# A change to a kernel

A Trainium2 kernel in raw Bass. Each change is traced through the code before it is run; then its result is given, and at the end why.

## The inputs

From the reference program:

~~~python
kernel_name = 'mk_adaln_d2_jaxref_r8_a43de1'
~~~

The reference program's inputs, by name, type and shape:

~~~text
L0_attn_x: float32 [8, 256, 256]
L0_attn_w_qkv: float32 [256, 6144]
L0_attn_w_out: float32 [2048, 256]
L0_ffn_lut: float32 [16]
L0_ffn_gate_idx: int32 [688, 256]
L0_ffn_up_idx: int32 [688, 256]
L0_ffn_down_idx: int32 [256, 688]
L0_c: float32 [8, 256]
L0_wmod: float32 [256, 1536]
L1_attn_Wqkv: float32 [256, 768]
L1_attn_Wproj: float32 [256, 256]
L1_attn_lambda_q1: float32 [8]
L1_attn_lambda_k1: float32 [8]
L1_attn_lambda_q2: float32 [8]
L1_attn_lambda_k2: float32 [8]
L1_ffn_gate_w: float32 [8, 256]
L1_ffn_w1: float32 [8, 352, 256]
L1_ffn_w2: float32 [8, 256, 176]
L1_c: float32 [8, 256]
L1_wmod: float32 [256, 1536]
~~~

## The kernel

This version passes the check below. Parts that the changes do not touch are left out, as marked.

~~~python
from contextlib import ExitStack
import concourse.bass as bass
from concourse import mybir
F32 = mybir.dt.float32
F32R = mybir.dt.float32r
I32 = mybir.dt.int32
ALU = mybir.AluOpType
ACT = mybir.ActivationFunctionType
AX = mybir.AxisListType.X
P = 128
B, T, C = 8, 256, 256
CC = C // P
TT = T // P
# ... lines 14 to 16 left out
FK = -(-INTER // P)
FP = FK * P
H1, D1 = 16, 8
SCALE1 = D1 ** -0.5
LAMBDA_INIT = 0.8 - 0.6 * 2.718281828459045 ** (-0.3)
EPS = 1e-5
# ... lines 23 to 28 stand in the diff
RING = 3
NEG = -(2.0 ** 100)
FLAT_B = 2 * CC * FP + FK * C
# ... lines 32 to 34 left out
def repeat(ap, axis, n):
    ap = ap.unsqueeze(axis)
    shape = list(ap.shape)
    shape[axis] = n
    return ap.broadcast_to(shape)
def program(nc, x_in, c_t0, c_t1, wmod0, wmod1, wqkv0, wout0, lut_b, ffn_idx, w_c, w_vp, lam_v, gatew, w_gu, w_d, out,
            phases=4):
    ctx = ExitStack()
    with ctx:
        def sb(name, shape, dt=F32):
            return ctx.enter_context(nc.sbuf_tensor(name, shape, dt))
        per, ahead = {}, {}
        def sem(name, events=1, head=0):
            made = ctx.enter_context(nc.semaphore(name))
            per[name], ahead[name] = events, head
            names[id(made)] = name
            return made
        def at(s, step, n=0):
            name = names[id(s)]
            return step * per[name] + (n + 1 + ahead[name])
        names = {}
        bank = [ctx.enter_context(nc.psum_tensor(f"bank{i}", [P, 512], F32)) for i in range(8)]
        tr_ps, y_ps = bank[6], bank[7]
# ... lines 58 to 60 left out
        ident = sb("ident", [P, P])
# ... lines 62 to 68 left out
        x_next = sb("x_next", [P, TT, C])
        xn = sb("xn", [P, TT, C])
        x_out = xn
        h_f = sb("h_f", [P, CC, T])
        y_t = sb("y_t", [P, CC, T])
# ... lines 74 to 77 left out
        mhalf = sb("mhalf", [P, 32])
# ... lines 79 to 88 left out
        low_q = sb("low_q", [P, 1])
        low_k = sb("low_k", [P, 1])
        lam_sb = sb("lam_sb", [P, 4, D1])
        lam_p = sb("lam_p", [P, 2, D1])
        lam_e = sb("lam_e", [P, 2])
        nlam = sb("nlam", [P, 1])
# ... lines 95 to 100 stand in the diff
        gw_sb = sb("gw_sb", [P, CC, E1])
        r_max = sb("r_max", [P, TT])
# ... lines 103 to 106 left out
        W = sb("W", [P, 32768], F32R)
        h = sb("h", [P, 2, CC, T], F32R)
        qk = sb("qk", [P, 2, 2, 2, T], F32R)
# ... lines 110 to 112 left out
        mask_r = sb("mask_r", [P, P], F32R)
        ident_r = sb("ident_r", [P, P], F32R)
# ... lines 115 to 122 left out
        WC = W[:, C0:C0 + 8192].rearrange("p (l m c n) -> p l m c n", l=2, m=4, c=CC)
        WVP = W[:, C0 + 8192:C0 + 10240].rearrange("p (l n) -> p l n", l=2)
        WV1 = WVP[:, :, 0:512].rearrange("p l (c n) -> p l c n", c=CC)
        WP1 = WVP[:, :, 512:1024].rearrange("p l (c n) -> p l c n", c=CC)
# ... lines 127 to 130 left out
        WDD = W[:, 0:2 * EK * C].rearrange("p (l n) -> p l n", l=2)
# ... lines 132 to 136 left out
        sg = work[:, 0:512].rearrange("p (s n) -> p s n", s=2)
        guf = work[:, 512:1024].rearrange("p (s n) -> p s n", s=2)
# ... lines 139 to 144 stand in the diff
        r_eq = work[:, 1408:1536].rearrange("p (t e j) -> p t e j", t=TT, e=E1)
        comb_r = qk[0:E1, 0, :, 0, :]
# ... lines 147 to 157 left out
        x_load = sem("x_load", 16, 16)
# ... lines 159 to 166 left out
        h_ok = sem("h_ok")
        y_full = sem("y_full")
        y_ev = sem("y_ev", 1, OFF)
        yt_full = sem("yt_full")
        x_moved = sem("x_moved", 1, OFF)
        gate_ok = sem("gate_ok")
        p_carrier = sem("p_carrier")
        carrier = sem("carrier")
# ... lines 175 to 201 left out
        qk_full, qk_hi, qk_lo = sem("qk_full", H0), sem("qk_hi", H0), sem("qk_lo", H0, OFF)
        s_full, s_max, s_exp = sem("s_full", H0), sem("s_max", H0), sem("s_exp", H0, OFF)
        s_rden, s_norm = sem("s_rden", H0), sem("s_norm", H0)
        pt_full, pt_hi, pt_lo = sem("pt_full", H0), sem("pt_hi", H0), sem("pt_lo", H0, OFF)
        o_full, o_hi, o_lo = sem("o_full", H0), sem("o_hi", H0), sem("o_lo", H0, OFF)
        v_full, v_hi, v_lo = sem("v_full", 8), sem("v_hi", 8), sem("v_lo", 8, OFF)
# ... lines 208 to 217 left out
        gu_full, gu_silu, gu_mul = sem("gu_full", FK), sem("gu_silu", FK), sem("gu_mul", FK, OFF)
        gu_hi, gu_lo, down_done = sem("gu_hi", FK), sem("gu_lo", FK, OFF), sem("down_done", FK - 1)
        eg_full, eg_silu, eg_up, eg_mul = sem("eg_full", EK), sem("eg_silu", EK), sem("eg_up", EK), sem("eg_mul", EK, OFF)
        eg_hi, eg_lo, edown = sem("eg_hi", EK), sem("eg_lo", EK, OFF), sem("edown", EK - 1)
        bc_full = sem("bc_full", EK)
        lg_full, lg_max, lg_exp, cb_ok, cbt_full, cb_hi, cb_lo = (
            sem("lg_full"), sem("lg_max"), sem("lg_exp"), sem("cb_ok"), sem("cbt_full"), sem("cb_hi"), sem("cb_lo", 1, OFF))
        dr_chain = sem("dr_chain", 7)
        v1_full, v1_ok = sem("v1_full"), sem("v1_ok", 1, OFF)
        c_full, c_hi, c_ok = sem("c_full", 8), sem("c_hi", 8), sem("c_ok", 8, OFF)
        e_full, e_max, e_exp, e_diff = sem("e_full", H1), sem("e_max", H1), sem("e_exp", H1, OFF), sem("e_diff", H1)
# ... lines 229 to 235 stand in the diff
            sp.sem_inc(x_load, 16)
            x9 = x_in.rearrange("(s t p) c -> s p t c", t=TT, p=P)
            sp.dma_start(x_cur[:, :, :], x9[0]).then_inc(x_first, 16)
            for n in range(N_A):
# ... lines 240 to 245 left out
                if n == RING:
                    sp.dma_start(x_next[:, :, :], x9[1]).then_inc(x_first, 16)
# ... lines 248 to 265 left out
        def _(pool):
# ... lines 267 to 273 left out
            def rstd_stage(s):
                pool.wait_ge(var_ok, at(var_ok, s))
                nc.gpsimd.tensor_tensor(rstd[:, :], ve[:, :], mhalf[:, 0:TT], ALU.pow).then_inc(rstd_ok, 1)
# ... lines 277 to 310 left out
            if phases > 1:
# ... lines 312 to 332 left out
                for b in range(B):
# ... lines 334 to 339 left out
                    if b in (0, 1):
                        for m in (2 * b, 2 * b + 1):
                            for c in range(CC):
                                src = repeat(q[:, m, c].rearrange("p (h d) -> p h d", d=D1), 2, 4)
                                hi = WC[:, 0, m, c].rearrange("p (h r d) -> p h r d", r=4, d=D1)
                                lo = WC[:, 1, m, c].rearrange("p (h r d) -> p h r d", r=4, d=D1)
# ... lines 346 to 360 left out
                        split_flat(n, WGU, k * PIECE, later[k][2], wd_ok)
                    rstd_stage(B + b + 1)
# ... lines 363 to 369 stand in the diff
                            link(nc.gpsimd.affine_select(out=flat[0:E1, 0:EI], in_=flat[0:E1, 0:EI], compare_op=cmp,
                                                         fill=0.0, base=base, pattern=[[sign, EI]],
                                                         channel_multiplier=-sign * I1))
                        link(nc.gpsimd.tensor_copy(sel, flat[0:E1, 0:EI]))
                    if 1 <= b <= 3:
                        lo = (b - 1) * PIECE
                        width = min(PIECE, EK * C - lo)
                        pool.dma_start(raw[:, b % 2, 0:width], w_d[:, lo:lo + width]).then_inc(idx_in, 16)
                        pool.wait_ge(idx_in, 16 * (B + b))
                        link(nc.gpsimd.tensor_copy(WDD[:, 0, lo:lo + width], raw[:, b % 2, 0:width]))
# ... lines 380 to 388 stand in the diff
        @block.scalar
        def _(act):
            act.sem_inc(s_exp, OFF)
            act.sem_inc(e_exp, OFF)
            act.sem_inc(t_ok, OFF)
            act.sem_inc(v1_ok, OFF)
            act.sem_inc(y_ev, OFF)
# ... lines 396 to 399 left out
            for n in range(N_MOD, N_A):
# ... lines 401 to 403 left out
                act.activation(wa(n, 0), slot(n, dim), ACT.Copy,
                               scale=SCALE0 if k < 12 and k % 3 == 0 else 1.0).then_inc(raw_hi, 1)
            def prep(s):
                act.wait_ge(xnt_full, at(xnt_full, s))
                act.wait_ge(mod_cp, at(mod_cp, s))
                for part in (h[:, 0], h_f):
                    for c in range(CC):
# ... lines 411 to 417 stand in the diff
                    last = nc.scalar.activation(y_t[:, c, :], y_ps[:, c * T:(c + 1) * T], ACT.Copy,
                                                scale=gate_now[:, c:c + 1])
                last.then_inc(y_ev, 1)
            prep(0)
            act.wait_ge(lam_ok, 1)
            nc.scalar.activation(lam_e[:, :], lam_e[:, :], ACT.Exp).then_inc(lam_exp, 1)
            with act.Fori(0, B) as b:
                for i in range(H0 + 3):
                    if 3 <= i:
# ... lines 427 to 430 left out
                        nc.scalar.activation(ot[:, n % 4, 0, :], bank[4][:, 0:T], ACT.Copy).then_inc(o_hi, 1)
# ... lines 432 to 458 left out
            if phases > 1:
                for n in range(NB):
                    lo, width = n * PIECE, min(PIECE, FLAT_B - n * PIECE)
                    act.wait_ge(raw2_in[n % RING], 16 * (n // RING + 1))
                    nc.scalar.activation(WB[:, 0, lo:lo + width], raw[:, n % RING, 0:width], ACT.Copy).then_inc(bc_hi, 1)
                with act.Fori(0, B) as b:
                    for k in range(FK + 1):
# ... lines 466 to 468 left out
                        if k == FK - 1:
                            prep(b + B + 1)
                        if k >= 1:
                            act.wait_ge(gu_mul, at(gu_mul, b, k - 1))
                            if k >= 5:
                                act.wait_ge(down_done, at(down_done, b, k - 5))
                            nc.scalar.activation(gu_slot(k - 1, 0), guf[:, (k - 1) % 2, :], ACT.Copy).then_inc(gu_hi, 1)
# ... lines 476 to 514 stand in the diff
                    for t in range(TT):
                        last = nc.scalar.activation(r_e[:, t, :], bank[3][:, t * E1:(t + 1) * E1], ACT.Exp,
                                                    bias=r_max[:, t:t + 1])
                    last.then_inc(lg_exp, 1)
                    for k in range(EK + 1):
# ... lines 520 to 522 left out
                        if k == 0:
                            act.wait_ge(cbt_full, at(cbt_full, b))
                            nc.scalar.activation(comb_r[:, 0], bank[3][0:E1, 0:T], ACT.Copy).then_inc(cb_hi, 1)
                        if k == EK - 1:
                            prep(b + 3 * B + 1)
                        if k >= 1:
                            act.wait_ge(eg_mul, at(eg_mul, b, k - 1))
                            if k >= 5:
                                act.wait_ge(edown, at(edown, b, k - 5))
                            nc.scalar.activation(gu_slot(k - 1, 0), guf[:, (k - 1) % 2, :], ACT.Copy).then_inc(eg_hi, 1)
                    finish(b + 3 * B)
        @block.vector
        def _(dve):
            seq = [0]
            def link(ins):
# ... lines 538 to 544 stand in the diff
                dve.wait_ge(mod_ps, 3 * (l + 1))
                src = bank[l][:, 0:96].rearrange("p (u k b) -> p u b k", u=2, k=6)
# ... lines 547 to 549 left out
            link(nc.vector.tensor_scalar(mod[:, :, 2:4], mod[:, :, 2:4], 1.0, None, ALU.add))
            gt = probs[:, 0].rearrange("p t n -> p (t n)")[:, 0:2 * (STEPS + 2)].rearrange("p (s k) -> p s k", k=2)
            ga = mod[:, :, 4:6]
            link(nc.vector.tensor_scalar(gt, ga, 0.0, 2.0, ALU.is_ge, ALU.mult))
            link(nc.vector.tensor_scalar(gt, gt, -1.0, None, ALU.add))
            link(nc.vector.tensor_tensor(ga, ga, gt, ALU.mult))
# ... lines 556 to 578 left out
            def prep(s, x, waits=True):
                n = [0]
                def step_link(ins):
                    n[0] += 1
                    ins.then_inc(dcom, 1)
                    dve.wait_ge(dcom, s * 2 + n[0])
                nc.vector.tensor_copy(mod_now[:, :], mod[:, s, 0:4]).then_inc(mod_cp, 1)
                for t in range(TT):
                    last = nc.vector.bn_stats(stats[:, t, :], x[:, t, :])
                step_link(last)
                dve.sem_inc(carrier, 1)
                for t in range(TT):
                    last = nc.vector.bn_aggr(mv[:, t, :], stats[:, t, :])
                step_link(last)
                nc.vector.tensor_scalar(ve[:, :], mv[:, :, 1], EPS, None, ALU.add).then_inc(var_ok, 1)
                dve.wait_ge(x_store, at(x_store, s - 2, 15))
                dve.sem_inc(carrier, 1)
                dve.wait_ge(rstd_ok, at(rstd_ok, s))
                for t in range(TT):
                    last = nc.vector.tensor_scalar(xn[:, t, :], x[:, t, :], mv[:, t, 0:1], rstd[:, t:t + 1],
                                                   ALU.subtract, ALU.mult)
                last.then_inc(xn_ok, 1)
            def prep_low(s):
                dve.wait_ge(h_hi, at(h_hi, s))
                nc.vector.tensor_tensor(h[:, 1], h_f[:, :, :], h[:, 0].bitcast(F32), ALU.subtract).then_inc(h_ok, 1)
            def gate(s):
                dve.wait_ge(y_ev, at(y_ev, s - 1))
                nc.vector.tensor_copy(gate_now[:, :], mod[:, s, 4:6]).then_inc(gate_ok, 1)
            def finish(s):
                dve.wait_ge(yt_full, at(yt_full, s))
                nc.vector.tensor_tensor(x_out[:, :, :], x_cur[:, :, :],
                                        tr_ps[:, :].rearrange("p (t n) -> p t n", t=TT), ALU.add).then_inc(dcom2, 1)
                dve.wait_ge(dcom2, at(dcom2, s))
                nc.vector.tensor_copy(x_cur[:, :, :], x_next[:, :, :]).then_inc(x_moved, 1)
# ... lines 613 to 666 left out
            if phases > 1:
                for n in range(NB):
                    lo, width = n * PIECE, min(PIECE, FLAT_B - n * PIECE)
# ... lines 670 to 672 left out
                with dve.Fori(0, B) as b:
                    gate(b + B)
                    for k in range(FK + 1):
                        if k < FK:
                            dve.wait_ge(gu_lo, at(gu_lo, b, k - 2))
                            dve.wait_ge(gu_silu, at(gu_silu, b, k))
                            nc.vector.tensor_tensor(guf[:, k % 2, :], sg[:, k % 2, :], bank[k % 4][:, T:2 * T], ALU.mult
                                                    ).then_inc(gu_mul, 1)
                        if k >= 1:
                            dve.wait_ge(gu_hi, at(gu_hi, b, k - 1))
                            nc.vector.tensor_tensor(gu_slot(k - 1, 1), guf[:, (k - 1) % 2, :],
                                                    gu_slot(k - 1, 0).bitcast(F32), ALU.subtract).then_inc(gu_lo, 1)
                        if k == 2:
                            dve.wait_ge(x_load, at(x_load, b + B - 1, 15))
                            prep(b + B + 1, x_next)
                        if k == FK - 1:
                            pass
# ... lines 690 to 764 stand in the diff
                    gate(b + 3 * B)
                    n = [0]
                    def step_link(ins):
                        ins.then_inc(dr_chain, 1)
                        dve.wait_ge(dr_chain, at(dr_chain, b, n[0]))
                        n[0] += 1
                    dve.wait_ge(lg_full, at(lg_full, b))
                    nc.vector.tensor_reduce(r_max[:, :], bank[3][:, 0:TT * E1].rearrange("p (t e) -> p t e", t=TT), AX,
                                            ALU.max, negate=True).then_inc(lg_max, 1)
                    dve.wait_ge(lg_exp, at(lg_exp, b))
                    ej = repeat(r_e[:, :, :], 2, E1)
# ... lines 776 to 813 left out
        def _(pe):
# ... lines 815 to 825 left out
            def three(ps, w, m, n, first=True, last=True, **kw):
                parts = [(0, 0), (0, 1), (1, 0)]
                for j in range(n):
                    for a, (wp, mp) in enumerate(parts):
                        ins = nc.tensor.matmul(ps, w(j, wp), m(j, mp), start=(first and j == 0 and a == 0),
                                               stop=(last and j == n - 1 and a == 2), **kw)
                return ins
            def prep(s):
                pe.wait_ge(xn_ok, at(xn_ok, s))
                pe.wait_ge(x_moved, at(x_moved, s - 2))
                for c in range(CC):
                    for t in range(TT):
                        last = nc.tensor.transpose(tr_ps[:, c * T + t * P:c * T + (t + 1) * P],
                                                   xn[:, t, c * P:(c + 1) * P], ident[:, :])
                last.then_inc(xnt_full, 1)
            def finish(s):
                pe.wait_ge(y_ev, at(y_ev, s))
                pe.wait_ge(h_hi, at(h_hi, s + 1))
                for t in range(TT):
                    for c in range(CC):
                        last = nc.tensor.transpose(tr_ps[:, t * C + c * P:t * C + (c + 1) * P],
                                                   y_t[:, c, t * P:(t + 1) * P], ident[:, :])
                last.then_inc(yt_full, 1)
# ... lines 849 to 912 left out
            if phases > 1:
                pe.wait_ge(raw2_used, NB)
                with pe.Fori(0, B) as b:
                    pe.wait_ge(h_ok, at(h_ok, b + B))
                    for k in range(FK + 2):
# ... lines 918 to 923 left out
                        if k == FK - 1:
                            prep(b + B + 1)
                        if k >= 2:
                            n = k - 2
                            pe.wait_ge(gu_lo, at(gu_lo, b, n))
                            for c in range(CC):
                                last = three(y_ps[:, c * T:(c + 1) * T], lambda j, a: WD[:, a, n, c * P:(c + 1) * P],
                                             lambda j, a: gu_slot(n, a), 1, first=(n == 0 and c == 0),
                                             last=(n == FK - 1), skip_group_check=True)
                            last.then_inc(y_full if n == FK - 1 else down_done, 1)
# ... lines 934 to 1016 stand in the diff
                    pe.wait_ge(h_ok, at(h_ok, b + 3 * B))
                    pe.wait_ge(cb_lo, at(cb_lo, b - 1))
# ... lines 1019 to 1023 left out
                    def spread(k):
                        pe.wait_ge(eg_mul, at(eg_mul, b, k - 2))
# ... lines 1026 to 1092 left out
~~~

## The check

Each version is built for the chip and then run in the instruction-level simulator with its race detector on. The run must end, and the outputs must be finite and agree with the reference within bounds. A version can fail by a data race, a semaphore race, a deadlock, NaN or inf, wrong values, a read of memory that it has not written, or a refusal by the build. The simulator fills memory that was never written with NaN and refuses most reads of bytes that still belong to an earlier tile.

## Change 1, to the kernel above

~~~diff
--- before.py
+++ after.py
@@ -23,6 +23,9 @@
 E1, I1 = 8, 176
 EI = E1 * I1
 EK = EI // P
+NARROW_AT = {0: (1, 0), 2: (1, 1), 4: (2, 0), 6: (2, 1), 8: (3, 0), 10: (3, 1)}
+DIFF_AT = 5
+PREP_AT = 11
 STEPS = 4 * B
 OFF = 8
 PIECE = 1024
@@ -95,6 +98,7 @@
         nmax1 = sb("nmax1", [P, 2, TT, 2])
         den1 = sb("den1", [P, 2, TT, 2])
         rall = sb("rall", [P, H1, TT, 2])
+        rall_old = sb("rall_old", [P, H1, TT])
         ratio = sb("ratio", [P, 2, TT])
         ssum = sb("ssum", [P, 32])
         tri = sb("tri", [P, E1, E1])
@@ -139,6 +143,7 @@
         pc = work[:, 0:1536].rearrange("p (s m n) -> p s m n", s=2, m=2)
         v1 = work[:, 1536:2048].rearrange("p (t n) -> p t n", t=TT)
         ptf = raw[:, 2, 0:768].rearrange("p (s n) -> p s n", s=2)
+        square = xn
         dr = pt[:, 0]
         comb = work[:, 1024:1280].rearrange("p (t n) -> p t n", t=TT)
         r_gt = work[:, 1280:1408].rearrange("p (t e j) -> p t e j", t=TT, e=E1)
@@ -229,7 +234,9 @@
         e_rec, e_rat = sem("e_rec", H1), sem("e_rat", H1)
         t_full, t_ok, av_done = sem("t_full", H1), sem("t_ok", H1, OFF), sem("av_done", H1, OFF)
         rms_in, rms_ok, d_ok, dt_full, dr_hi, dr_lo = (sem(n) for n in ("rms_in", "rms_ok", "d_ok", "dt_full", "dr_hi", "dr_lo"))
-        d_chain = sem("d_chain", 3)
+        d_chain, r_moved, d_read = sem("d_chain", 3), sem("r_moved"), sem("d_read", 1, OFF)
+        def narrow_ps(g, m):
+            return tr_ps if (g, m) == (0, 1) else bank[0]
         @block.sync
         def _(sp):
             sp.sem_inc(x_store, 16)
@@ -363,7 +370,10 @@
             if phases > 2:
                 pool.wait_ge(y_full, at(y_full, 2 * B - 1))
                 flat = raw[:, :, :].rearrange("p s n -> p (s n)")
-                for b in range(B):
+                for b in range(B + 1):
+                    if b:
+                        pool.wait_ge(rms_in, at(rms_in, b - 1))
+                        nc.gpsimd.tensor_tensor(ssum[:, :], ssum[:, :], mhalf[:, :], ALU.pow).then_inc(rms_ok, 1)
                     if b == 0:
                         link(nc.gpsimd.memset(flat[0:E1, 0:EI], 1.0))
                         for cmp, base, sign in ((ALU.is_ge, 0, 1), (ALU.is_ge, I1 - 1, -1)):
@@ -380,9 +390,8 @@
                         link(nc.gpsimd.tensor_tensor(WDD[:, 1, lo:lo + width], raw[:, b % 2, 0:width],
                                                      WDD[:, 0, lo:lo + width].bitcast(F32), ALU.subtract))
                         pool.sem_inc(wd_ok, 1)
-                    rstd_stage(2 * B + b + 1)
-                    pool.wait_ge(rms_in, at(rms_in, b))
-                    nc.gpsimd.tensor_tensor(ssum[:, :], ssum[:, :], mhalf[:, :], ALU.pow).then_inc(rms_ok, 1)
+                    if b < B:
+                        rstd_stage(2 * B + b + 1)
             if phases > 3:
                 with pool.Fori(3 * B, 4 * B) as s:
                     rstd_stage(s + 1)
@@ -411,7 +420,7 @@
                         last = nc.scalar.activation(part[:, c, :], tr_ps[:, c * T:(c + 1) * T], ACT.Identity,
                                                     bias=mod_now[:, c:c + 1], scale=mod_now[:, 2 + c:3 + c])
                 last.then_inc(h_hi, 1)
-            def finish(s):
+            def finish(s, y_ps=y_ps):
                 act.wait_ge(y_full, at(y_full, s))
                 act.wait_ge(gate_ok, at(gate_ok, s))
                 for c in range(CC):
@@ -476,39 +485,56 @@
                     finish(b + B)
             if phases > 2:
                 nc.scalar.activation(warm[:, :], mhalf[:, 0:1], ACT.Exp)
-                with act.Fori(0, B) as b:
-                    act.wait_ge(v1_full, at(v1_full, b))
-                    nc.scalar.activation(v1[:, :, :].rearrange("p t n -> p (t n)"), bank[0][:, :], ACT.Copy).then_inc(v1_ok, 1)
-                    def narrow(g, m):
-                        act.wait_ge(c_full, at(c_full, b, 2 * g + m))
-                        nc.scalar.activation(qk[:, m, 0].rearrange("p x n -> p (x n)"), bank[0][:, :], ACT.Copy
-                                             ).then_inc(c_hi, 1)
-                    narrow(0, 0)
-                    narrow(0, 1)
-                    for i in range(H1 + 2):
-                        if i >= 2:
-                            n = i - 2
-                            act.wait_ge(t_full, at(t_full, b, n))
-                            act.wait_ge(av_done, at(av_done, b, n - 2))
-                            nc.scalar.activation(ptf[:, n % 2, :], bank[4][:, 0:384], ACT.Copy).then_inc(t_ok, 1)
-                        if i < H1:
-                            act.wait_ge(e_max, at(e_max, b, i))
-                            for t in range(TT):
-                                keys = (t + 1) * P
-                                ps = bank[(1, 3)[i % 2] if t else (2, 5)[i % 2]]
-                                for m in range(2):
-                                    last = nc.scalar.activation(pc[:, i % 2, m, t * P:t * P + keys],
-                                                                ps[:, m * keys:(m + 1) * keys], ACT.Exp,
-                                                                bias=nmax1[:, i % 2, t, m:m + 1],
-                                                                accum_out=den1[:, i % 2, t, m:m + 1])
-                            last.then_inc(e_exp, 1)
-                        if i % 4 in (1, 2) and i // 4 + 1 < 4:
-                            narrow(i // 4 + 1, i % 4 - 1)
-                        if i == 14:
-                            prep(b + 2 * B + 1)
-                    act.wait_ge(dt_full, at(dt_full, b))
-                    nc.scalar.activation(dr[:, 0].rearrange("p c n -> p (c n)"), bank[4][:, :], ACT.Copy).then_inc(dr_hi, 1)
-                    finish(b + 2 * B)
+                def narrow(b, g, m):
+                    act.wait_ge(c_full, at(c_full, b, 2 * g + m))
+                    nc.scalar.activation(qk[:, m, 0].rearrange("p x n -> p (x n)"), narrow_ps(g, m)[:, :], ACT.Copy
+                                         ).then_inc(c_hi, 1)
+                def head_step(b, i, cur=True, prev=True, following=True):
+                    n = i - 2
+                    if n >= 0 or prev:
+                        act.wait_ge(t_full, at(t_full, b, n))
+                        act.wait_ge(av_done, at(av_done, b, n - 2))
+                        nc.scalar.activation(ptf[:, n % 2, :], bank[4][:, 0:384], ACT.Copy).then_inc(t_ok, 1)
+                    if i == 3 and cur:
+                        act.wait_ge(v1_full, at(v1_full, b))
+                        act.wait_ge(av_done, at(av_done, b - 1, H1 - 1))
+                        nc.scalar.activation(v1[:, :, :].rearrange("p t n -> p (t n)"), tr_ps[:, :], ACT.Copy
+                                             ).then_inc(v1_ok, 1)
+                    if cur:
+                        act.wait_ge(e_max, at(e_max, b, i))
+                        for t in range(TT):
+                            keys = (t + 1) * P
+                            ps = bank[(1, 3)[i % 2] if t else (2, 5)[i % 2]]
+                            for m in range(2):
+                                last = nc.scalar.activation(pc[:, i % 2, m, t * P:t * P + keys],
+                                                            ps[:, m * keys:(m + 1) * keys], ACT.Exp,
+                                                            bias=nmax1[:, i % 2, t, m:m + 1],
+                                                            accum_out=den1[:, i % 2, t, m:m + 1])
+                        last.then_inc(e_exp, 1)
+                    if cur and i in NARROW_AT:
+                        narrow(b, *NARROW_AT[i])
+                    if i == DIFF_AT and prev:
+                        act.wait_ge(dt_full, at(dt_full, b - 1))
+                        nc.scalar.activation(dr[:, 0].rearrange("p c n -> p (c n)"), tr_ps[:, :], ACT.Copy
+                                             ).then_inc(dr_hi, 1)
+                    if i == DIFF_AT + 2 and prev:
+                        finish(b + 2 * B - 1, tr_ps)
+                    if i == PREP_AT + 2 and cur:
+                        prep(b + 2 * B + 1)
+                    if i == PREP_AT + 3 and following:
+                        narrow(b + 1, 0, 0)
+                        narrow(b + 1, 0, 1)
+                narrow(0, 0, 0)
+                narrow(0, 0, 1)
+                for i in range(H1):
+                    head_step(0, i, prev=False)
+                with act.Fori(1, B - 1) as b:
+                    for i in range(H1):
+                        head_step(b, i)
+                for i in range(H1):
+                    head_step(B - 1, i, following=False)
+                for i in range(DIFF_AT + 3):
+                    head_step(B, i, cur=False, following=False)
             if phases > 3:
                 with act.Fori(0, B) as b:
                     act.wait_ge(lg_max, at(lg_max, b))
@@ -538,7 +564,7 @@
                 seq[0] += 1
                 ins.then_inc(dchain, 1)
                 dve.wait_ge(dchain, seq[0])
-            for s_ in (qk_lo, pt_lo, o_lo, v_lo, x_moved, gu_lo, eg_lo, gu_mul, eg_mul, c_ok, cb_lo):
+            for s_ in (qk_lo, pt_lo, o_lo, v_lo, x_moved, d_read, gu_lo, eg_lo, gu_mul, eg_mul, c_ok, cb_lo):
                 dve.sem_inc(s_, OFF)
             link(nc.vector.memset(mod[:, STEPS:, :], 0.0))
             for l in range(2):
@@ -690,75 +716,99 @@
                     prep_low(b + B + 1)
                     finish(b + B)
             if phases > 2:
-                with dve.Fori(0, B) as b:
-                    gate(b + 2 * B)
-                    def narrow(g, m):
-                        dve.wait_ge(c_hi, at(c_hi, b, 2 * g + m))
-                        for x in range(2):
+                def narrow(b, g, m):
+                    dve.wait_ge(c_hi, at(c_hi, b, 2 * g + m))
+                    for x in range(2):
+                        last = nc.vector.scalar_tensor_tensor(
+                            out=v[:, g % 2, m, x, 0:T], in0=qk[:, m, 0, x, :].bitcast(F32),
+                            scalar=(low_q, low_k)[x][:, 0:1], in1=narrow_ps(g, m)[:, x * T:(x + 1) * T],
+                            op0=ALU.mult, op1=ALU.add)
+                    last.then_inc(c_ok, 1)
+                def output(b, stage):
+                    def step_link(ins, n):
+                        ins.then_inc(d_chain, 1)
+                        dve.wait_ge(d_chain, at(d_chain, b, n))
+                    yv = y_t[:, :, :].rearrange("p t (h d) -> p t h d", h=H1)
+                    if stage == 0:
+                        dve.wait_ge(av_done, at(av_done, b, H1 - 1))
+                        r1 = repeat(rall_old[:, :, :].rearrange("p h t -> p t h"), 3, 16)
+                        step_link(nc.vector.tensor_tensor(yv, y_ps[:, :].rearrange("p (t h d) -> p t h d", t=TT, h=H1),
+                                                          r1, ALU.mult), 0)
+                        dve.sem_inc(d_read, 1)
+                        step_link(nc.vector.tensor_tensor(square[:, :, :], y_t[:, :, :], y_t[:, :, :], ALU.mult), 1)
+                        step_link(nc.vector.tensor_reduce(ssum[:, :],
+                                                          square[:, :, :].rearrange("p t (h d) -> p (t h) d", h=H1),
+                                                          AX, ALU.add), 2)
+                        dve.sem_inc(carrier, 1)
+                        cc = (1.0 - LAMBDA_INIT) ** 2
+                        nc.vector.tensor_scalar(ssum[:, :], ssum[:, :], 1.0 / (16 * cc), EPS / cc, ALU.mult, ALU.add
+                                                ).then_inc(rms_in, 1)
+                    else:
+                        dve.wait_ge(rms_ok, at(rms_ok, b))
+                        rr = repeat(ssum[:, :].rearrange("p (t h) -> p t h", t=TT), 3, 16)
+                        nc.vector.tensor_tensor(yv, yv, rr, ALU.mult).then_inc(d_ok, 1)
+                def head_step(b, i, cur=True, prev=True, following=True):
+                    if cur:
+                        dve.wait_ge(e_full, at(e_full, b, i))
+                        for t in range(TT):
+                            keys = (t + 1) * P
+                            ps = bank[(1, 3)[i % 2] if t else (2, 5)[i % 2]]
+                            last = nc.vector.tensor_reduce(nmax1[:, i % 2, t, :],
+                                                           ps[:, 0:2 * keys].rearrange("p (m n) -> p m n", m=2),
+                                                           AX, ALU.max, negate=True)
+                        last.then_inc(e_max, 1)
+                    if cur and i - 1 in NARROW_AT:
+                        narrow(b, *NARROW_AT[i - 1])
+                    if i == 1 and prev:
+                        nc.vector.tensor_copy(rall_old[:, :, :], rall[:, :, :, 0]).then_inc(r_moved, 1)
+                        dve.wait_ge(r_moved, at(r_moved, b - 1))
+                    n = i - 1
+                    if n >= 0 and cur or n < 0 and prev:
+                        dve.wait_ge(e_exp, at(e_exp, b, n))
+                        nc.vector.reciprocal(rall[:, n % H1, :, :], den1[:, n % 2, :, :]).then_inc(e_rec, 1)
+                        dve.wait_ge(e_rec, at(e_rec, b, n))
+                        nc.vector.scalar_tensor_tensor(out=ratio[:, n % 2, :], in0=den1[:, n % 2, :, 0],
+                                                       scalar=nlam[:, 0:1], in1=rall[:, n % H1, :, 1], op0=ALU.mult,
+                                                       op1=ALU.mult).then_inc(e_rat, 1)
+                        dve.wait_ge(e_rat, at(e_rat, b, n))
+                        for t in range(TT):
+                            lo, hi = t * P, t * P + (t + 1) * P
                             last = nc.vector.scalar_tensor_tensor(
-                                out=v[:, g % 2, m, x, 0:T], in0=qk[:, m, 0, x, :].bitcast(F32),
-                                scalar=(low_q, low_k)[x][:, 0:1], in1=bank[0][:, x * T:(x + 1) * T],
-                                op0=ALU.mult, op1=ALU.add)
-                        last.then_inc(c_ok, 1)
-                    narrow(0, 0)
-                    narrow(0, 1)
-                    for i in range(H1 + 1):
-                        if i < H1:
-                            dve.wait_ge(e_full, at(e_full, b, i))
-                            for t in range(TT):
-                                keys = (t + 1) * P
-                                ps = bank[(1, 3)[i % 2] if t else (2, 5)[i % 2]]
-                                last = nc.vector.tensor_reduce(nmax1[:, i % 2, t, :],
-                                                               ps[:, 0:2 * keys].rearrange("p (m n) -> p m n", m=2),
-                                                               AX, ALU.max, negate=True)
-                            last.then_inc(e_max, 1)
-                        if i >= 1:
-                            n = i - 1
-                            dve.wait_ge(e_exp, at(e_exp, b, n))
-                            nc.vector.reciprocal(rall[:, n, :, :], den1[:, n % 2, :, :]).then_inc(e_rec, 1)
-                            dve.wait_ge(e_rec, at(e_rec, b, n))
-                            nc.vector.scalar_tensor_tensor(out=ratio[:, n % 2, :], in0=den1[:, n % 2, :, 0],
-                                                           scalar=nlam[:, 0:1], in1=rall[:, n, :, 1], op0=ALU.mult,
-                                                           op1=ALU.mult).then_inc(e_rat, 1)
-                            dve.wait_ge(e_rat, at(e_rat, b, n))
-                            for t in range(TT):
-                                lo, hi = t * P, t * P + (t + 1) * P
-                                last = nc.vector.scalar_tensor_tensor(
-                                    out=pc[:, n % 2, 0, lo:hi], in0=pc[:, n % 2, 1, lo:hi],
-                                    scalar=ratio[:, n % 2, t:t + 1], in1=pc[:, n % 2, 0, lo:hi], op0=ALU.mult, op1=ALU.add)
-                            last.then_inc(e_diff, 1)
-                        if i % 4 in (1, 2) and i // 4 + 1 < 4:
-                            narrow(i // 4 + 1, i % 4 - 1)
-                        if i == 8:
-                            dve.wait_ge(x_load, at(x_load, b + 2 * B - 1, 15))
-                            prep(b + 2 * B + 1, x_next)
-                        if i == 15:
-                            prep_low(b + 2 * B + 1)
-                    n = [0]
-                    def step_link(ins):
-                        ins.then_inc(d_chain, 1)
-                        dve.wait_ge(d_chain, at(d_chain, b, n[0]))
-                        n[0] += 1
-                    yv = y_t[:, :, :].rearrange("p t (h d) -> p t h d", h=H1)
-                    dve.wait_ge(av_done, at(av_done, b, H1 - 1))
-                    r1 = repeat(rall[:, :, :, 0].rearrange("p h t -> p t h"), 3, 16)
-                    step_link(nc.vector.tensor_tensor(yv, y_ps[:, :].rearrange("p (t h d) -> p t h d", t=TT, h=H1), r1,
-                                                      ALU.mult))
-                    step_link(nc.vector.tensor_tensor(v1[:, :, :], y_t[:, :, :], y_t[:, :, :], ALU.mult))
-                    step_link(nc.vector.tensor_reduce(ssum[:, :], v1[:, :, :].rearrange("p t (h d) -> p (t h) d", h=H1),
-                                                      AX, ALU.add))
-                    dve.sem_inc(carrier, 1)
-                    cc = (1.0 - LAMBDA_INIT) ** 2
-                    nc.vector.tensor_scalar(ssum[:, :], ssum[:, :], 1.0 / (16 * cc), EPS / cc, ALU.mult, ALU.add
-                                            ).then_inc(rms_in, 1)
-                    dve.wait_ge(rms_ok, at(rms_ok, b))
-                    rr = repeat(ssum[:, :].rearrange("p (t h) -> p t h", t=TT), 3, 16)
-                    nc.vector.tensor_tensor(yv, yv, rr, ALU.mult).then_inc(d_ok, 1)
-                    dve.wait_ge(dr_hi, at(dr_hi, b))
-                    nc.vector.tensor_tensor(dr[:, 1].rearrange("p c n -> p (c n)"), bank[4][:, :],
-                                            dr[:, 0].rearrange("p c n -> p (c n)").bitcast(F32), ALU.subtract
-                                            ).then_inc(dr_lo, 1)
-                    finish(b + 2 * B)
+                                out=pc[:, n % 2, 0, lo:hi], in0=pc[:, n % 2, 1, lo:hi],
+                                scalar=ratio[:, n % 2, t:t + 1], in1=pc[:, n % 2, 0, lo:hi], op0=ALU.mult, op1=ALU.add)
+                        last.then_inc(e_diff, 1)
+                    if i == 2 and prev:
+                        gate(b + 2 * B - 1)
+                    if i == 3 and prev:
+                        output(b - 1, 0)
+                    if i == 4 and prev:
+                        output(b - 1, 1)
+                    if i == DIFF_AT + 1 and prev:
+                        dve.wait_ge(dr_hi, at(dr_hi, b - 1))
+                        nc.vector.tensor_tensor(dr[:, 1].rearrange("p c n -> p (c n)"), tr_ps[:, :],
+                                                dr[:, 0].rearrange("p c n -> p (c n)").bitcast(F32), ALU.subtract
+                                                ).then_inc(dr_lo, 1)
+                    if i == DIFF_AT + 4 and prev:
+                        finish(b + 2 * B - 1)
+                    if i == PREP_AT and cur:
+                        dve.wait_ge(x_load, at(x_load, b + 2 * B - 1, 15))
+                        prep(b + 2 * B + 1, x_next)
+                    if i == PREP_AT + 2 and cur:
+                        prep_low(b + 2 * B + 1)
+                    if i == PREP_AT + 3 and following:
+                        narrow(b + 1, 0, 0)
+                        narrow(b + 1, 0, 1)
+                narrow(0, 0, 0)
+                narrow(0, 0, 1)
+                for i in range(H1):
+                    head_step(0, i, prev=False)
+                with dve.Fori(1, B - 1) as b:
+                    for i in range(H1):
+                        head_step(b, i)
+                for i in range(H1):
+                    head_step(B - 1, i, following=False)
+                for i in range(DIFF_AT + 5):
+                    head_step(B, i, cur=False, following=False)
             if phases > 3:
                 link(nc.vector.memset(comb[:, :, :], 0.0))
                 with dve.Fori(0, B) as b:
@@ -934,83 +984,100 @@
                     finish(b + B)
             if phases > 2:
                 pe.wait_ge(wc_ok, 3)
-                with pe.Fori(0, B) as b:
-                    pe.wait_ge(h_ok, at(h_ok, b + 2 * B))
-                    pe.wait_ge(c_ok, at(c_ok, b - 1, 7))
-                    for t in range(TT):
-                        last = three(bank[0][:, t * C:(t + 1) * C], lambda j, a: h[:, a, j, t * P:(t + 1) * P],
-                                     lambda j, a: WV1[:, a, j, :], CC)
-                    last.then_inc(v1_full, 1)
-                    def narrow(g, m):
-                        if g == 0 and m == 0:
+                def narrow(b, g, m):
+                    if g == 0:
+                        pe.wait_ge(h_ok, at(h_ok, b + 2 * B))
+                    pe.wait_ge(c_ok, at(c_ok, b, 2 * g + m - 1 - (g == 0 and m == 1)))
+                    for x in range(2):
+                        last = three(narrow_ps(g, m)[:, x * T:(x + 1) * T],
+                                     lambda j, a: WC[:, a, 2 * m + x, j, g * P:(g + 1) * P],
+                                     lambda j, a: h[:, a, j, :], CC)
+                    last.then_inc(c_full, 1)
+                def head_step(b, i, cur=True, prev=True, following=True):
+                    if cur:
+                        g, lo = i // 4, 32 * (i % 4)
+                        if i % 4 == 0:
+                            pe.wait_ge(c_ok, at(c_ok, b, 2 * g + 1))
+                        pe.wait_ge(e_exp, at(e_exp, b, i - 2))
+                        for t in range(TT):
+                            keys = (t + 1) * P
+                            ps = bank[(1, 3)[i % 2] if t else (2, 5)[i % 2]]
+                            for m in range(2):
+                                nc.tensor.matmul(ps[:, m * keys:(m + 1) * keys],
+                                                 v[lo:lo + 32, g % 2, m, 0, t * P:(t + 1) * P],
+                                                 v[lo:lo + 32, g % 2, m, 1, 0:keys], start=(m == 0), stop=False,
+                                                 skip_group_check=True)
+                        for t in range(TT):
+                            keys = (t + 1) * P
+                            ps = bank[(1, 3)[i % 2] if t else (2, 5)[i % 2]]
+                            masked = ps[:, 0:2 * keys].rearrange("p (m n) -> p m n", m=2)[:, :, keys - P:]
+                            last = nc.tensor.matmul(masked, ident_r[:, :], repeat(mask_r[:, :], 1, 2),
+                                                    start=False, stop=True, skip_group_check=True)
+                        last.then_inc(e_full, 1)
+                    if i == 0 and cur:
+                        pe.wait_ge(c_ok, at(c_ok, b, 1))
+                        for t in range(TT):
+                            last = three(tr_ps[:, t * C:(t + 1) * C], lambda j, a: h[:, a, j, t * P:(t + 1) * P],
+                                         lambda j, a: WV1[:, a, j, :], CC)
+                        last.then_inc(v1_full, 1)
+                    if cur and i in NARROW_AT:
+                        narrow(b, *NARROW_AT[i])
+                    n = i - 2
+                    if n >= 0 and cur or n < 0 and prev:
+                        pe.wait_ge(e_diff, at(e_diff, b, n))
+                        pe.wait_ge(t_ok, at(t_ok, b, n - 1))
+                        for k, lo in enumerate((0, P, 2 * P)):
+                            last = nc.tensor.transpose(bank[4][:, k * P:(k + 1) * P], pc[:, n % 2, 0, lo:lo + P],
+                                                       ident[:, :])
+                        last.then_inc(t_full, 1)
+                    n = i - 3
+                    if n >= 0 and cur or n < 0 and prev:
+                        pe.wait_ge(t_ok, at(t_ok, b, n))
+                        if n == 0:
                             pe.wait_ge(v1_ok, at(v1_ok, b))
-                        else:
-                            pe.wait_ge(c_ok, at(c_ok, b, 2 * g + m - 1))
-                        for x in range(2):
-                            last = three(bank[0][:, x * T:(x + 1) * T],
-                                         lambda j, a: WC[:, a, 2 * m + x, j, g * P:(g + 1) * P],
-                                         lambda j, a: h[:, a, j, :], CC)
-                        last.then_inc(c_full, 1)
-                    narrow(0, 0)
-                    narrow(0, 1)
-                    for i in range(H1 + 3):
-                        if i < H1:
-                            g, lo = i // 4, 32 * (i % 4)
-                            if i % 4 == 0:
-                                pe.wait_ge(c_ok, at(c_ok, b, 2 * g + 1))
-                            pe.wait_ge(e_exp, at(e_exp, b, i - 2))
+                            pe.wait_ge(y_ev, at(y_ev, 2 * B - 1))
+                            pe.wait_ge(d_read, at(d_read, b - 1))
+                        o = n % H1 * 16
+                        nc.tensor.matmul(y_ps[:, o:o + 16], ptf[:, n % 2, 0:P], v1[:, 0, o:o + 16], start=True,
+                                         stop=True)
+                        nc.tensor.matmul(y_ps[:, T + o:T + o + 16], ptf[:, n % 2, P:2 * P], v1[:, 0, o:o + 16],
+                                         start=True, stop=False)
+                        nc.tensor.matmul(y_ps[:, T + o:T + o + 16], ptf[:, n % 2, 2 * P:3 * P], v1[:, 1, o:o + 16],
+                                         start=False, stop=True).then_inc(av_done, 1)
+                    if i == DIFF_AT and prev:
+                        pe.wait_ge(d_ok, at(d_ok, b - 1))
+                        if cur:
+                            pe.wait_ge(v1_ok, at(v1_ok, b))
+                        for c in range(CC):
                             for t in range(TT):
-                                keys = (t + 1) * P
-                                ps = bank[(1, 3)[i % 2] if t else (2, 5)[i % 2]]
-                                for m in range(2):
-                                    nc.tensor.matmul(ps[:, m * keys:(m + 1) * keys],
-                                                     v[lo:lo + 32, g % 2, m, 0, t * P:(t + 1) * P],
-                                                     v[lo:lo + 32, g % 2, m, 1, 0:keys], start=(m == 0), stop=False,
-                                                     skip_group_check=True)
-                            for t in range(TT):
-                                keys = (t + 1) * P
-                                ps = bank[(1, 3)[i % 2] if t else (2, 5)[i % 2]]
-                                masked = ps[:, 0:2 * keys].rearrange("p (m n) -> p m n", m=2)[:, :, keys - P:]
-                                last = nc.tensor.matmul(masked, ident_r[:, :], repeat(mask_r[:, :], 1, 2),
-                                                        start=False, stop=True, skip_group_check=True)
-                            last.then_inc(e_full, 1)
-                        if 2 <= i <= H1 + 1:
-                            n = i - 2
-                            pe.wait_ge(e_diff, at(e_diff, b, n))
-                            pe.wait_ge(t_ok, at(t_ok, b, n - 1))
-                            for k, (q, lo) in enumerate(((0, 0), (1, P), (1, 2 * P))):
-                                last = nc.tensor.transpose(bank[4][:, k * P:(k + 1) * P], pc[:, n % 2, 0, lo:lo + P],
-                                                           ident[:, :])
-                            last.then_inc(t_full, 1)
-                        if i >= 3:
-                            n = i - 3
-                            pe.wait_ge(t_ok, at(t_ok, b, n))
-                            if n == 0:
-                                pe.wait_ge(v1_ok, at(v1_ok, b))
-                                pe.wait_ge(y_ev, at(y_ev, b + 2 * B - 1))
-                            o = n * 16
-                            nc.tensor.matmul(y_ps[:, o:o + 16], ptf[:, n % 2, 0:P], v1[:, 0, o:o + 16], start=True,
-                                             stop=True)
-                            nc.tensor.matmul(y_ps[:, T + o:T + o + 16], ptf[:, n % 2, P:2 * P], v1[:, 0, o:o + 16],
-                                             start=True, stop=False)
-                            nc.tensor.matmul(y_ps[:, T + o:T + o + 16], ptf[:, n % 2, 2 * P:3 * P], v1[:, 1, o:o + 16],
-                                             start=False, stop=True).then_inc(av_done, 1)
-                        if i % 4 in (1, 2) and i // 4 + 1 < 4:
-                            narrow(i // 4 + 1, i % 4 - 1)
-                        if i == 12:
-                            prep(b + 2 * B + 1)
-                    pe.wait_ge(d_ok, at(d_ok, b))
-                    for c in range(CC):
-                        for t in range(TT):
-                            last = nc.tensor.transpose(bank[4][:, c * T + t * P:c * T + (t + 1) * P],
-                                                       y_t[:, t, c * P:(c + 1) * P], ident[:, :])
-                    last.then_inc(dt_full, 1)
-                    pe.wait_ge(dr_lo, at(dr_lo, b))
-                    for c in range(CC):
-                        last = three(y_ps[:, c * T:(c + 1) * T], lambda j, a: WP1[:, a, j, c * P:(c + 1) * P],
-                                     lambda j, a: dr[:, a, j, :], CC)
-                    last.then_inc(y_full, 1)
-                    finish(b + 2 * B)
+                                last = nc.tensor.transpose(tr_ps[:, c * T + t * P:c * T + (t + 1) * P],
+                                                           y_t[:, t, c * P:(c + 1) * P], ident[:, :])
+                        last.then_inc(dt_full, 1)
+                    if i == DIFF_AT + 2 and prev:
+                        pe.wait_ge(dr_lo, at(dr_lo, b - 1))
+                        for c in range(CC):
+                            last = three(tr_ps[:, c * T:(c + 1) * T], lambda j, a: WP1[:, a, j, c * P:(c + 1) * P],
+                                         lambda j, a: dr[:, a, j, :], CC)
+                        last.then_inc(y_full, 1)
+                    if i == DIFF_AT + 3 and prev:
+                        finish(b + 2 * B - 1)
+                    if i == PREP_AT + 1 and cur:
+                        prep(b + 2 * B + 1)
+                    if i == PREP_AT + 3 and following:
+                        narrow(b + 1, 0, 0)
+                        narrow(b + 1, 0, 1)
+                pe.wait_ge(x_moved, at(x_moved, 2 * B - 1))
+                narrow(0, 0, 0)
+                narrow(0, 0, 1)
+                for i in range(H1):
+                    head_step(0, i, prev=False)
+                with pe.Fori(1, B - 1) as b:
+                    for i in range(H1):
+                        head_step(b, i)
+                for i in range(H1):
+                    head_step(B - 1, i, following=False)
+                for i in range(DIFF_AT + 4):
+                    head_step(B, i, cur=False, following=False)
             if phases > 3:
                 pe.wait_ge(wd_ok, NGU + 3)
                 with pe.Fori(0, B) as b:
~~~

### Trace

1. The diff, hunk by hunk.
   - Constants: `NARROW_AT`, `DIFF_AT = 5`, `PREP_AT = 11`.
   - `rall_old` [P, 16, 2] is added in SBUF, 128 bytes per partition. `square = xn` is an alias.
   - Semaphores `r_moved` and `d_read` (head OFF) are added. `narrow_ps` gives `tr_ps` for (0, 1) and `bank[0]` otherwise.
   - Pool: `range(B + 1)`, with the `rms_in`/`rms_ok` power one trip later and `rstd_stage` guarded by `b < B`.
   - ACT: `finish` takes `y_ps`. The attention loop becomes `head_step(b, i, cur, prev, following)`: trip 0 peeled, `Fori(1, B - 1)`, trip B-1 peeled, then a tail with b = B.
   - DVE: `d_read` is primed with OFF. The same pipelining is applied, with `output` split over i = 3 and 4.
   - PE: the same pipelining. V1, the differential transposes and the projection move to `tr_ps`.

2. Does `square = xn` overwrite live data? In trip b, `output(b-1, 0)` runs at i = 3. The last `xn` writer was `prep(b + 2B)` at i = 11 of trip b-1, read by PE at i = 12. DVE passed `prep_low` at i = 13, which waits `h_hi`; ACT signals that only after `xnt_full`. The store from `x_out` is closed by `dve.wait_ge(x_store, at(x_store, s - 2, 15))` inside that prep. The alias is safe.

3. Does `rall_old` hold a full trip? At i = 0, n = -1, so `n % H1` = 15 and `rall[:, 15]` is written, followed by the wait on `e_rec`. At i = 1 the copy stands before the n = 0 reciprocal, and DVE waits `r_moved` for b: one increment per trip from b = 1, so the value b matches. Its bytes are written before `output` reads them at i = 3.

4. `y_ps` reuse. PE at i = 3, n = 0, waits `at(d_read, b - 1)` = b + 8. The semaphore starts at 8 and gains one after each first step of `output` has been waited for through `step_link`. For b = 0 the value 8 is already present. The new AV writes therefore follow the reading of the old ones.

5. `tr_ps` within one trip:
   - `narrow(b+1, 0, 1)` at i = 14 waits `h_ok`, which follows ACT's prep reads.
   - V1 at i = 0 waits `c_ok(b, 1)`, after the DVE read.
   - The transposes at i = 5 wait `v1_ok`.
   - The projection at i = 7 waits `dr_lo`, after both readers of the transposes.
   - `finish` at i = 8 waits `y_ev`, and prep at i = 12 waits `x_moved(s - 2)`, where s - 2 = b + 2B - 1 is the finish at i = 9.

   No two users of the bank are left unordered.

6. The `v` halves. Group 2 enters `v[0]` on DVE at i = 5 and 7, after `e_full` for head 4 or later, so heads 0 to 3 have been multiplied (matmuls finish in program order, as the Trainium skill's TensorE page states). Group 1 enters `v[1]` at i = 1 and 3, after heads 12 to 15 of the old trip. Group 3 at i = 9 and 11 follows heads 4 to 7, and group 0 of the next trip at i = 14 follows heads 8 to 11.

7. A middle trip's wait order, b = 1.
   - At i = 3, PE waits `v1_ok`, which ACT gives at its i = 3 after `t_full` for n = 1; PE issues those transposes earlier in the same step. `d_read` needs `av_done(0, 15)`, issued by PE at i = 2.
   - At i = 5, PE waits `d_ok` from DVE i = 4, which needs pool's `rms_ok`. Pool trip 1 waits `rms_in(0)` before `rstd_stage(2B + 2)`, the same order as DVE's i = 3 and i = 11.
   - At i = 7, ACT's finish waits `y_full`, issued by PE at i = 7 after DVE i = 6.

   The middle trip advances.

8. Trip 0 with `prev=False`. PE issues `t_full` for i = 2..15, that is 14 increments (n = 0..13). ACT's condition `if n >= 0 or prev` gives the same 14. In trips 1 to 7 each engine does 16, starting at n = -2. After trip 7 both counts are 14 + 7 * 16 = 126.

9. The tail, b = B = 8, `cur=False`, `prev=True`. Are the engines' conditions still alike?
   - PE: `if n >= 0 and cur or n < 0 and prev:` holds for i = 0 and 1 only (n = -2, -1). `t_full` ends at 128.
   - ACT: `if n >= 0 or prev:` holds at every i of `range(DIFF_AT + 3)`, so for i = 0..7, with n = -2..5.

   At i = 0 ACT waits `at(t_full, 8, -2)` = 128 - 2 + 1 = 127, and at i = 1 it waits 128; both are met. At i = 2, n = 0, it waits `at(t_full, 8, 0)` = 129.

10. Can anything raise `t_full` to 129? The only printed increment is `last.then_inc(t_full, 1)` in PE's `head_step`, and it has been counted out. `t_full` is declared `sem("t_full", H1)` with no head, so no offset fills the gap. The printed priming loop on DVE does not name it, and ACT's printed opening primes `t_ok`, not `t_full`. Parts of the file are left out, but the numbering by H1 leaves the value 129 to a ninth trip that PE does not make.

11. What depends on ACT beyond that wait? At the tail's i = 5 ACT should raise `dr_hi` for b - 1 = 7. DVE at i = 6 waits `dr_hi`, so `dr_lo` never comes. PE at i = 7 waits `dr_lo(7)`, so `y_full` and `finish(3B - 1)` never run. PE cannot reach its phase 4 code, and DVE stops at i = 6. Pool has met `rms_in(7)`, but its phase 4 `rstd_stage` needs a DVE prep that is never reached. No engine can free ACT.

12. The DVE tail runs to i = 9 and uses `n >= 0 and cur or n < 0 and prev`, so it takes only n = -1 at i = 0. The PE tail's AV block takes n = -3..-1 at i = 0..2, which completes `av_done` at 8 + 128. Its DIFF transposes skip `v1_ok` when `cur` is false, which fits, since no V1 was produced. ACT's transfer condition is the one out of line.

13. New operands: the `tensor_copy` and strided reads are SBUF accesses on DVE; `tr_ps` and `bank[0]` are touched only by PE, ACT and DVE; pool works on `ssum` in SBUF. `rall_old` adds only 128 bytes per partition, and the full total cannot be formed from the printed lines.

14. Weighing: the pipelined trips hold in steps 2 to 7, with no unordered access or unwritten read found. The ACT tail's wait for 129 against a final count of 128 is certain on every schedule and blocks DVE and PE. The forecast is a deadlock in the epilogue of phase 3, at ACT's `head_step(B, 2, ...)`.

Verdict before the run: it deadlocks (chance of passing: 3 in 100).

### Result

The version deadlocked.

~~~text
DeadlockException: Deadlock detected!
simulate(): machine quiescent with 34 timeline(s) still parked — deadlock:
  core 0 I-106: parked on SemWait { wait: SyncWait { sync_type: semaphore, id: 126, ant_name: Some("x_moved"), wait_mode: sem_ge_reg, wait_value: None, wait_reg: Some("SP_tmp_103") }, receive_overhead_ns: 0 }
  core 0 I-1482: parked on SemWait { wait: SyncWait { sync_type: semaphore, id: 199, ant_name: Some("t_full"), wait_mode: sem_ge_imm, wait_value: Some(129), wait_reg: None }, receive_overhead_ns: 4 }
  core 0 I-3017: parked on SemWait { wait: SyncWait { sync_type: semaphore, id: 206, ant_name: Some("dr_hi"), wait_mode: sem_ge_imm, wait_value: Some(8), wait_reg: None }, receive_overhead_ns: 7 }
  core 0 I-539: parked on SemWait { wait: SyncWait { sync_type: semaphore, id: 117, ant_name: Some("var_ok"), wait_mode: sem_ge_reg, wait_value: None, wait_reg: Some("Pool_tmp_536") }, receive_overhead_ns: 35 }
  core 0 I-5629: parked on SemWait { wait: SyncWait { sync_type: semaphore, id: 207, ant_name: Some("dr_lo"), wait_mode: sem_ge_imm, wait_value: Some(8), wait_reg: None }, receive_overhead_ns: 29 }
[cut]
~~~

## Trying a fix

Step 9 found it: I-1482's `t_full` wait for 129 is ACT's tail at `i = 2`. Step 11 explains the `dr_hi` and `dr_lo` waits for 8. ACT needs the condition PE uses; `n >= 0` without `cur` admits heads that PE never transposes.

~~~diff
--- before.py
+++ after.py
@@ -492,5 +492,5 @@
                 def head_step(b, i, cur=True, prev=True, following=True):
                     n = i - 2
-                    if n >= 0 or prev:
+                    if n >= 0 and cur or n < 0 and prev:
                         act.wait_ge(t_full, at(t_full, b, n))
                         act.wait_ge(av_done, at(av_done, b, n - 2))
~~~

ACT's tail now copies only `n = -2` and `-1`, waiting for 127 and 128, so `dr_hi`, `dr_lo`, `y_full` and the last `finish` can follow. Trips 0 to 7 keep their conditions. No space or count is added; `t_ok` ends at 8 + 128. The tail from `i = 2` and the change to phase 4 have not run, and left-out lines there could hide a race, but the printed waits order the shared buffers. Chance of passing: 88 in 100.

The patched version passed the check.

The run confirms the one changed guard: the drain ends and phase 4 completes in the simulator (no chip run was made). This cures the fault. It adds no wait and gives up neither overlap nor part of the change, since trips 0 to 7 evaluate the guard as before. The printed PE and DVE guards need no such mending. The forecast's doubt about a hidden race guessed at left-out lines; no race was reported. Its words that the tail from `i = 2` had not run hold for ACT alone: the first message has DVE waiting for `dr_hi` at `i = 6` and PE for `dr_lo` at `i = 7` of the same tail.

## Why change 1 failed

The rule comes from the code: a wait for at least a count needs increments that add up to it, and only PE raises `t_full` in the printed lines. Before the change both guards gave sixteen heads in every trip: `if i >= 2:` within `range(H1 + 2)` on ACT, `if 2 <= i <= H1 + 1:` on PE. No drain call existed.

A chip would be harmed too: the Trainium skill's page on debugging hangs names unsatisfiable semaphore waits as a usual cause of a kernel hang (not run).

The trace in hindsight. The forecast was right, and by the true cause. Steps 9 and 10 decided it, and the message bears out step 11's chain. Step 10 admitted that left-out lines might raise `t_full`; the message settles that doubt, since the wait was never met. The orderings of steps 2 to 7 and the drain counts of step 12 are supported by the patched version, which alters only ACT's guard; that is a simulator result and settles nothing about the chip.

To carry over. When a loop is software-pipelined with a drain call, evaluate each engine's guard with the drain's flags and compare the total of increments with the largest value waited for. Guards that agree in the first and middle trips can still differ in the drain.
